# A change to a kernel

A Trainium2 kernel in raw Bass. Each change is traced through the code before it is run; then its result is given, and at the end why.

## The inputs

From the reference program:

~~~python
kernel_name = 'mk_seq_preln_d1_jaxref_r4_0d9228'
~~~

The reference program's inputs, by name, type and shape:

~~~text
L0_attn_x: float32 [2, 2048, 256]
L0_attn_Wq: float32 [256, 256]
L0_attn_bq: float32 [256]
L0_attn_Wk: float32 [256, 256]
L0_attn_bk: float32 [256]
L0_attn_Wv: float32 [256, 256]
L0_attn_bv: float32 [256]
L0_attn_Wo: float32 [256, 256]
L0_attn_bo: float32 [256]
L0_attn_nrope_freq: float32 [1]
L0_ffn_gate_w: float32 [8, 256]
L0_ffn_w_up: float32 [8, 768, 256]
L0_ffn_w_down: float32 [8, 256, 384]
L0_ffn_sg_gate: float32 [384, 256]
L0_ffn_sg_up: float32 [384, 256]
L0_ffn_sg_down: float32 [256, 384]
~~~

## The kernel

This version passes the check below. Parts that the changes do not touch are left out, as marked.

~~~python
import concourse.bass as bass
from concourse import mybir
from contextlib import ExitStack
import numpy as np
def add_ffn_kernel(nc, x, wq, bq, wk, bk, wv, bv, wo, bo, freq, gate_t, experts, out):
    F32, F16, I32, U32 = mybir.dt.float32, mybir.dt.float16, mybir.dt.int32, mybir.dt.uint32
    ALU, ACT, AX = mybir.AluOpType, mybir.ActivationFunctionType, mybir.AxisListType
    ds = bass.ds
    P = 128
    N, D = x.shape
    B, H, HD = 2, 4, 64
    T = N // B
    NT, TB = N // P, T // P
    KD = D // P
    QB = 512
    NQ = T // QB
    NK = T // P
    HP = H // 2
    NBLK = B * NQ * HP
# ... lines 20 to 26 stand in the diff
    UPW = KD * 2 * FF
    DNW = 3 * D
    EARLY = 6
# ... lines 30 to 36 stand in the diff
    ROT = 2.0 * np.pi / (T - 1)
    ctx = ExitStack()
    with ctx:
        def sb(name, shape, dt):
            return ctx.enter_context(nc.sbuf_tensor(name, shape, dt))
        def sem(name):
            return ctx.enter_context(nc.semaphore(name))
        UP16 = EARLY * UPW * 2
        QK16 = H * T
        wide = sb("wide", [P, UP16 + 4 * QK16 + 2 * TB * D], F16)
# ... lines 47 to 53 stand in the diff
        Q2 = wide[:, UP16 + 3 * QK16:UP16 + 4 * QK16].rearrange("p (h t) -> p h t", h=H)
        V = wide[:, UP16 + 4 * QK16:].bitcast(F32).rearrange("p (t d) -> p t d", t=TB)
        xres = sb("xres", [P, NT, D], F32)
        ring = sb("ring", [P, 4 * 2 * QB], F32)
        Pr = ring[:, :].rearrange("p (s h q) -> p s h q", s=4, h=2)
        accp = sb("accp", [P, 2, QB], F32)
        accd = sb("accd", [P, 2, QB], F32)
        pvraw = sb("pvraw", [P, QB], F32)
        recip = sb("recip", [P, QB], F32)
        OT = sb("OT", [P, HP, QB], F32)
        stage = sb("stage", [P, 2, CH], F32)
        wqkv = sb("wqkv", [P, 2, KD, 3 * D], F16)
        wo_sb = sb("wo_sb", [P, KD, D], F32)
        bias = sb("bias", [P, 3 * D], F32)
        bo_sb = sb("bo_sb", [P, D], F32)
        cos = sb("cos", [P, TB, RH], F32)
        sin = sb("sin", [P, TB, RH], F32)
        mt = sb("mt", [P, 2 * QB // P, P], F16)
        mx = sb("mx", [P, 2 * QB // P, T // 512], F32)
        m8 = sb("m8", [P, 2 * QB // P], F32)
        idf = sb("idf", [P, P], F32)
        idh = sb("idh", [P, P], F16)
        ones = sb("ones", [P, HD], F32)
        stats = sb("stats", [P, NT, 6], F32)
        mean = sb("mean", [P, NT], F32)
        dm = sb("dm", [P, TB], F32)
        var = sb("var", [P, TB], F32)
        rstd = sb("rstd", [P, NT], F32)
# ... lines 82 to 87 stand in the diff
        xn = [slot(0, s, D) for s in range(2)]
        xh = [slot(512, s, D).bitcast(F16).rearrange("p (a d) -> p a d", a=2) for s in range(2)]
        xT = [slot(1024, s, D).bitcast(F16).rearrange("p (a c) -> p a c", a=4) for s in range(2)]
        qk = [slot(1536, s, 2 * D) for s in range(2)]
        ra = slot(2560, 0, 256).rearrange("p (h c j) -> p h c j", h=2 * H, c=2)
# ... lines 93 to 99 stand in the diff
        iot = sb("iot", [P, SLOT_TILES + 16 + 8], F32)
# ... lines 101 to 108 stand in the diff
        def half(i):
            return banks[i].bitcast(F16)
        def spair(s):
            return psum[:, 2 * s:2 * s + 2, :]
        xtp = [half(4 + s)[:, 0:512].rearrange("p (a c) -> p a c", a=4) for s in range(2)]
        q1ps = half(6)[:, 0:512].rearrange("p (h c) -> p h c", h=H)
        qlps = half(6)[0:HD, 512:1024].rearrange("p (h c) -> p h c", h=H)
        kps = half(7)[:, 0:512].rearrange("p (h c) -> p h c", h=H)
        mtps = half(7).rearrange("p (h c) -> p h c", h=2)
        pvps = banks[6]
        def upc(m, part):
            return w_up[:, ds(m * (4 * FF) + part * 2 * FF, 2 * FF)]
        x_in = [sem(f"x_in{b}") for b in range(B)]; f_in = sem("f_in"); w_in = sem("w_in"); b_in = sem("b_in"); k_in = sem("k_in")
        pset = sem("pset"); dset = sem("dset"); aset = sem("aset"); ln_ready = sem("ln_ready")
        dch = sem("dch"); sums_done = sem("sums_done"); mom = sem("mom"); root = sem("root")
        xn_ready = sem("xn_ready"); xhi_ready = sem("xhi_ready"); xlo_ready = sem("xlo_ready")
        xtp_ready = sem("xtp_ready"); xt_ready = sem("xt_ready")
        qkv_ready = sem("qkv_ready"); qk_ready = sem("qk_ready"); v_ready = sem("v_ready")
        ra_ready = sem("ra_ready"); rope_done = sem("rope_done")
        hi_done = sem("hi_done"); qlo_done = sem("qlo_done"); tr_q = sem("tr_q"); tr_k = sem("tr_k")
        q_stored = sem("q_stored"); k_stored = sem("k_stored")
        a_ready = sem("a_ready"); max_done = sem("max_done"); m8_done = sem("m8_done")
        negm = sem("negm"); mT_ready = sem("mT_ready"); mrow = sem("mrow")
        s_ready = sem("s_ready"); exp_done = sem("exp_done"); pv_done = sem("pv_done")
        pacc = sem("pacc"); dacc = sem("dacc"); accp_free = sem("accp_free")
# ... lines 134 to 148 stand in the diff
            return not (isinstance(k, int) and k < 2)
        def schedule(e, b, *stages):
            def tick(k):
                for ahead, stage_ in stages:
                    if 0 <= k + ahead < TB:
                        stage_(b, k + ahead, (k + ahead) % 2)
            for k in range(-NORM, 0):
                tick(k)
            with e.Fori(0, (TB - NORM) // 2) as i:
                for j in range(2):
                    for ahead, stage_ in stages:
                        stage_(b, i * 2 + j + ahead, (j + ahead) % 2)
            for k in range((TB - NORM) // 2 * 2, TB):
                tick(k)
        def row_sums(dve, t):
            nc.vector.bn_stats(stats[:, ds(t, 1), :].rearrange("p a n -> p (a n)"),
                               xres[:, ds(t, 1), :].rearrange("p a d -> p (a d)")).then_inc(sums_done, 1)
        def moments(dve, t, c):
            st, mu, va = stats[:, ds(t, TB), :], mean[:, ds(t, TB)], var[:, :]
# ... lines 168 to 182 left out
        def moments_end(dve, t, c):
# ... lines 184 to 186 left out
            nc.vector.tensor_copy(rstd[:, ds(t, TB)], var[:, :]).then_inc(root, 1)
# ... lines 188 to 192 left out
        def blocks(e, b, prologue, block, last):
            n = b * (NQ * HP)
            prologue(n, b)
            block(n, b, 0, 0, (0, 1), False, None)
            with e.Fori(0, NQ - 1) as q:
                m = b * (2 * NQ - 2) + q * 2
                block(n + q * 2 + 1, b, q, 1, (q + 1, 0), False, m)
                block(n + q * 2 + 2, b, q + 1, 0, (q + 1, 1), True, m + 1)
            block(n + 2 * NQ - 1, b, NQ - 1, 1, None, False, None)
            last(n, b)
        block_ = nc.Block()
        block_.__enter__()
        @block_.sync
        def _(sp):
            for c in range(4):
                sp.dma_start(xres[:, 8 * c:8 * c + 8, :],
                             x[c * 1024:(c + 1) * 1024, :].rearrange("(t p) d -> p t d", p=P)).then_inc(x_in[c // 2], 16)
            for i, w in enumerate((wq, wk, wv)):
# ... lines 211 to 223 stand in the diff
                    sp.wait_ge(wl_done, i * 2 + j + 1)
                    sp.dma_start(stage[:, j, :], experts[:, ds((i * 2 + j + 2) * CH, CH)]).then_inc(st_in[j], 16)
        @block_.gpsimd
        def _(pool):
            pool.memset(idf[:, :], 0.0).then_inc(pset, 1)
            pool.memset(idh[:, :], 0.0).then_inc(pset, 1)
            pool.iota(jpos[:, 0:RH], pattern=[[1, RH]], base=0, channel_multiplier=0,
                      allow_small_or_imprecise_dtypes=True).then_inc(pset, 1)
            pool.iota(jpos[:, RH:RH + TB], pattern=[[P, TB]], base=0, channel_multiplier=1,
                      allow_small_or_imprecise_dtypes=True).then_inc(pset, 1)
            pool.wait_ge(pset, 4)
            for m in (idf, idh):
                pool.affine_select(out=m[:, :], in_=m[:, :], compare_op=ALU.not_equal, fill=1.0,
                                   base=0, pattern=[[-1, P]], channel_multiplier=1).then_inc(pset, 1)
            pool.memset(ones[:, :], 1.0).then_inc(pset, 1)
            pool.memset(mt[:, :, :].rearrange("p a c -> p (a c)").bitcast(U32), 0).then_inc(pset, 1)
            pool.wait_ge(pset, 8)
            pool.memset(K2[HD:P, :, :].rearrange("p a c -> p (a c)").bitcast(U32), 0).then_inc(pset, 1)
            pool.memset(Q2[HD:P, :, :].rearrange("p a c -> p (a c)").bitcast(U32), 0).then_inc(pset, 1)
            pool.wait_ge(pset, 10)
# ... lines 244 to 256 stand in the diff
            for ahead in (rope_done, pacc):
                pool.sem_inc(ahead, AHEAD)
            def none(b, k, s):
                pass
            def rope(b, k, s):
                g = b * TB + k
                X = qk[s].rearrange("p (h c j) -> p h c j", h=2 * H, c=4)[:, :, 2:4, :]
                cb = cos[:, ds(k, 1), :].unsqueeze(2).broadcast_to([P, 2 * H, 2, RH])
                sbb = sin[:, ds(k, 1), :].unsqueeze(2).broadcast_to([P, 2 * H, 2, RH])
                pool.wait_ge(qk_ready, g + 1)
                pool.wait_ge(rope_done, (g) * 2 + AHEAD)
                pool.tensor_tensor(ra, X, cb, ALU.mult).then_inc(ra_ready, 1)
                pool.tensor_tensor(rb, X, sbb, ALU.mult).then_inc(ra_ready, 1)
                pool.wait_ge(ra_ready, (g + 1) * 2)
                pool.tensor_tensor(X[:, :, 0, :], ra[:, :, 0, :], rb[:, :, 1, :], ALU.subtract).then_inc(rope_done, 1)
                pool.tensor_tensor(X[:, :, 1, :], ra[:, :, 1, :], rb[:, :, 0, :], ALU.add).then_inc(rope_done, 1)
            def prologue(n, b):
                pool.wait_ge(xn_ready, b * TB + TB)
                bo4 = bo_sb[:, :].unsqueeze(1).broadcast_to([P, 4, D])
                for c in range(4):
                    xs = xres[:, ds(b * TB + 4 * c, 4), :]
                    pool.tensor_tensor(xs, xs, bo4, ALU.add).then_inc(bo_added, 1)
            def block(n, b, q, hp, nxt, add, m):
                pool.wait_ge(accp_free, n + 1)
                for j in range(1, 13):
                    pool.wait_ge(exp_done, n * NK + j + 1)
                    if j == 1:
                        pool.tensor_tensor(accp[:, :, :], Pr[:, 0, :, :], Pr[:, 1, :, :], ALU.add).then_inc(pacc, 1)
                    else:
                        pool.wait_ge(pacc, n * 12 + j - 1 + AHEAD)
                        pool.tensor_tensor(accp[:, :, :], accp[:, :, :], Pr[:, j % 4, :, :], ALU.add).then_inc(pacc, 1)
# ... lines 288 to 290 left out
            with pool.Fori(0, B) as b:
# ... lines 292 to 294 left out
        def _(act):
            for ahead in (q_stored, pv_copied):
                act.sem_inc(ahead, AHEAD)
            act.dma_start(sm[:, 0:1], freq.rearrange("(a n) -> a n", a=1).broadcast_to([P, 1])).then_inc(f_in, 16)
            for i, v in enumerate((bq, bk, bv)):
                act.dma_start(bias[:, i * D:(i + 1) * D],
                              v.rearrange("(a n) -> a n", a=1).broadcast_to([P, D])).then_inc(b_in, 16)
            act.dma_start(bo_sb[:, :], bo.rearrange("(a n) -> a n", a=1).broadcast_to([P, D])).then_inc(b_in, 16)
# ... lines 303 to 327 left out
            def s3(b, k, s):
# ... lines 329 to 332 left out
                nc.scalar.activation(qtok[s].rearrange("p h (a c) -> p h a c", a=2),
                                     qv.unsqueeze(2).broadcast_to([P, H, 2, HD]), ACT.Copy).then_inc(hi_done, 1)
                nc.scalar.activation(ktok[s][:, :, 0:HD], kv, ACT.Copy).then_inc(hi_done, 1)
            def s3b(b, k, s):
                g = b * TB + k
                act.wait_ge(tr_q, g + 1)
                nc.scalar.activation(Q1[:, :, ds(k * P, P)], q1ps, ACT.Copy).then_inc(q_stored, 1)
                nc.scalar.activation(Q2[0:HD, :, ds(k * P, P)], qlps, ACT.Copy).then_inc(q_stored, 1)
            def none(*a):
                pass
            def block(n, b, q, hp, nxt, add, m):
                for kt in range(NK):
# ... lines 345 to 354 left out
                    if kt == 5 and m is not None:
                        act.wait_ge(st_in[1 - hp], b * ((NQ - 1) * 16) + (q + (hp == 1)) * 16)
                        nc.scalar.activation(upc(m, 0), stage[:, 1 - hp, :], ACT.Copy, scale=XS_).then_inc(wh_done, 1)
# ... lines 358 to 360 left out
            with act.Fori(0, B) as b:
# ... lines 362 to 364 left out
        def _(dve):
# ... lines 366 to 375 left out
            dve.wait_ge(pset, 4)
            link(nc.vector.tensor_scalar(jpos[:, 0:RH], jpos[:, 0:RH], sm[:, 5:6], None, ALU.mult))
            dve.wait_ge(aset, 3)
            link(nc.vector.tensor_tensor(ang, jpos[:, RH:RH + TB].unsqueeze(2).broadcast_to([P, TB, RH]),
                                         jpos[:, 0:RH].unsqueeze(1).broadcast_to([P, TB, RH]), ALU.mult))
# ... lines 381 to 399 left out
            nc.vector.sem_inc(dacc, 3)
            for ahead in (ot_ready, recip_done, k_stored, wo_added):
                dve.sem_inc(ahead, AHEAD)
            def s1(b, k, s):
# ... lines 404 to 406 left out
                nc.vector.tensor_scalar(xn[s], xres[:, ds(g, 1), :].rearrange("p a d -> p (a d)"),
                                        mean[:, ds(g, 1)], rstd[:, ds(g, 1)], ALU.subtract, ALU.mult).then_inc(xn_ready, 1)
# ... lines 409 to 412 left out
            def s2(b, k, s):
# ... lines 414 to 419 left out
                nc.vector.scalar_tensor_tensor(out=V[:, ds(k, 1), :].rearrange("p a d -> p (a d)"),
# ... lines 421 to 429 left out
            def s3b(b, k, s):
                g = b * TB + k
                dve.wait_ge(tr_k, g + 1)
                nc.vector.tensor_copy(K1[:, :, ds(k * P, P)], kps).then_inc(k_stored, 1)
                nc.vector.tensor_copy(K2[0:HD, :, ds(k * P, P)], kps[0:HD]).then_inc(k_stored, 1)
# ... lines 435 to 437 left out
            def max_col(n):
# ... lines 439 to 441 left out
                nc.vector.tensor_scalar(mt[:, :, HD:HD + 1], m8[:, :].unsqueeze(2), -1.0, None, ALU.mult).then_inc(negm, 1)
            def max_row(n, b, q, hp):
                dve.wait_ge(mT_ready, n + 1)
                nc.vector.tensor_copy(Q2[HD:HD + 1, 2 * hp:2 * hp + 2, ds(q * QB, QB)], mtps[HD:HD + 1]).then_inc(mrow, 1)
# ... lines 446 to 452 left out
            def add_out(b, q, r):
                dve.wait_ge(wo_ready, (b * NQ + q) * 2 + r + 1)
                xs = xres[:, ds(b * TB + q * 4 + 2 * r, 2), :]
                nc.vector.tensor_tensor(xs, banks[7][:, :].rearrange("p (a d) -> p a d", a=2), xs, ALU.add).then_inc(wo_added, 1)
# ... lines 457 to 461 left out
            def block(n, b, q, hp, nxt, add, m):
                for kt in range(NK):
# ... lines 464 to 484 left out
                    if kt == 12 and m is not None:
                        dve.wait_ge(wh_done, m + 1)
                        nc.vector.scalar_tensor_tensor(out=upc(m, 1), in0=stage[:, 1 - hp, :], scalar=XS_, in1=upc(m, 0),
                                                       op0=ALU.mult, op1=ALU.subtract).then_inc(wl_done, 1)
                    if kt == 14:
# ... lines 490 to 493 left out
                        nc.vector.tensor_tensor(accd[:, :, :], accd[:, :, :], accp[:, :, :], ALU.add).then_inc(dacc, 1)
                        dve.wait_ge(dacc, n * 3 + 5)
                        nc.vector.sem_inc(accp_free, 1)
                dve.wait_ge(exp_done, n * NK + 16)
                nc.vector.tensor_tensor(accd[:, :, :], accd[:, :, :], Pr[:, 3, :, :], ALU.add).then_inc(dacc, 1)
            def last(n, b):
                for j in range(4):
                    reciprocals(n + 8, j)
                normed(n + 8, 1)
                moments(dve, b * -TB + TB, b + 1)
                add_out(b, NQ - 1, 0)
                moments_end(dve, b * -TB + TB, b + 1)
                add_out(b, NQ - 1, 1)
            with dve.Fori(0, B) as b:
                schedule(dve, b, (NORM, s1), (SPLIT, s1b), (PROJ, s2), (STORE, s3b), (SPLITQK, s3))
                blocks(dve, b, prologue, block, last)
# ... lines 510 to 516 stand in the diff
                g = b * TB + k
                pe.wait_ge(xlo_ready, g + 1)
                if reused(k):
                    pe.wait_ge(xt_ready, g - 1)
                for a in range(4):
                    m = nc.tensor.transpose(xtp[s][:, a, :], xh[s][:, a // 2, (a % 2) * P:(a % 2 + 1) * P], idh[:, :])
                m.then_inc(xtp_ready, 1)
            def s2(b, k, s):
                g = b * TB + k
                pe.wait_ge(xt_ready, g + 1)
                if reused(k):
                    pe.wait_ge(v_ready, g - 1)
                parts = [(xp, wp, c) for xp, wp in ((0, 0), (0, 1), (1, 0)) for c in range(KD)]
                for o, (bank, lo, hi) in enumerate(((2 * s, 0, 2 * D), (2 * s + 1, 2 * D, 3 * D))):
                    for j, (xp, wp, c) in enumerate(parts):
                        m = nc.tensor.matmul(banks[bank][:, 0:hi - lo], xT[s][:, 2 * xp + c, :], wqkv[:, wp, c, lo:hi],
# ... lines 533 to 547 left out
            def a_mm(n, q, hp, a):
# ... lines 549 to 552 left out
                nc.tensor.matmul(banks[4 + a % 2][:, :], Q1[:, h, ds(q * QB + qt * P, P)], K1[:, h, kc * 512:(kc + 1) * 512],
# ... lines 554 to 559 left out
            def scores(n, q, hp, kt, between=None):
                for hh in range(2):
# ... lines 562 to 565 left out
                    nc.tensor.matmul(o, K1[:, h, kt * P:(kt + 1) * P], Q1[:, h, ds(q * QB, QB)], start=True, stop=False)
                    m = nc.tensor.matmul(o, K2[:, h, kt * P:(kt + 1) * P], Q2[:, h, ds(q * QB, QB)], start=False, stop=True)
# ... lines 568 to 636 left out
            with pe.Fori(0, B) as b:
# ... lines 638 to 640 left out
        xn2 = [accp[:, s // 2, s % 2 * D:(s % 2 + 1) * D] for s in range(4)]
        xf = [accd[:, s // 2, s % 2 * D:(s % 2 + 1) * D].rearrange("p (k c) -> p k c", k=KD) for s in range(4)]
        st_w = [stage[:, 0, :], stage[:, 1, :], ring[:, 0:CH], ring[:, CH:2 * CH]]
        spare = [stage[:, :, :].rearrange("p a n -> p (a n)"), OT[:, :, :].rearrange("p a n -> p (a n)"),
                 wqkv[:, :, :, :].rearrange("p a k n -> p (a k n)").bitcast(F32)]
        def col(i, n=NT * 8, o=0):
# ... lines 647 to 650 left out
        i8 = col(1).bitcast(U32).rearrange("p (t e) -> p t e", e=8)
        i8f = col(2, NT * 2).rearrange("p (t k) -> p t k", k=2)
        oh = [col(3 + k).rearrange("p (t e) -> p t e", e=8) for k in range(2)]
        m16 = col(5, 128).bitcast(F16)
# ... lines 655 to 662 left out
        posf = col(13, NT * 2).rearrange("p (k t) -> p k t", k=2)
        tcmp = col(14, SLOT_TILES * 7).rearrange("p (j e) -> p j e", e=7)
        dif = col(13, 32, 64)
        edif = col(13, 32, 96)
        one = col(13, 32, 128)
        exf = col(13, SLOT_TILES, 160)
# ... lines 669 to 671 left out
        def dnc(e, part):
            return w_dn[:, ds(e * (2 * DNW), 2 * DNW)].rearrange("p (k a d) -> p k a d", k=3, a=2)[:, :, part, :]
        def source(d):
            return NE * UPW + d * DNW
        def flow(e, stages, early=None, weights=None, middle=None, rest=None):
            def tick(k, j):
                for ahead, stage_ in stages:
                    if not isinstance(k, int) or 0 <= k + ahead < NT:
# ... lines 680 to 684 left out
            with e.Fori(0, TB // 4 - 1) as i:
# ... lines 686 to 693 left out
            with e.Fori(0, TB // 4) as i:
                for j in range(4):
                    tick(i * 4 + (TB - 4 + j), j)
            for k in range(NT - 4, NT):
# ... lines 698 to 705 left out
        def _(sp):
            def piece(i, j):
                o = i * (2 * CH) + (2 * EARLY + j) * CH if j < 2 else i * (2 * DNW) + source(j - 2)
                sp.dma_start(st_w[j], experts[:, ds(o, CH)]).then_inc(w2_in[j], 16)
            for j in range(4):
                piece(0, j)
            with sp.Fori(0, LATE // 2 - 1) as i:
                for j in range(4):
                    sp.wait_ge(w2l, i * 4 + (j + 1))
                    piece(i + 1, j)
            for j in range(NE - LATE):
                sp.wait_ge(w2l, 2 * LATE - 4 + j + 1)
                sp.dma_start(st_w[j], experts[:, source(LATE + j):source(LATE + j + 1)]).then_inc(w2_in[j], 16)
        @prep.gpsimd
        def _(pool):
            def low(t, s):
                pool.wait_ge(hi2, t + 1)
                pool.tensor_tensor(xs[:, ds(t, 1), D:2 * D], xn2[s].unsqueeze(1), xs[:, ds(t, 1), 0:D],
# ... lines 724 to 726 left out
        def _(act):
            act.sem_inc(xf_ready, 4)
            def high(t, s):
                act.wait_ge(xn2_ready, t + 1)
                nc.scalar.activation(xs[:, ds(t, 1), 0:D], xn2[s].unsqueeze(1), ACT.Copy).then_inc(hi2, 1)
# ... lines 732 to 749 left out
        def _(pe):
            pe.sem_inc(lg_ready, 4)
            pe.wait_ge(g_in, 16)
# ... lines 753 to 758 left out
            def logits(t, s):
                pe.wait_ge(xf_ready, t + 5)
                for c in range(KD):
                    m = nc.tensor.matmul(banks[4][:, ds(t * 8, 8)], xf[s][:, c, :], gate[:, c, :], start=(c == 0), stop=(c == KD - 1))
# ... lines 763 to 765 left out
        def _(dve):
            def norm(t, s):
# ... lines 768 to 770 left out
                nc.vector.tensor_scalar(xn2[s], xres[:, ds(t, 1), :].rearrange("p a d -> p (a d)"),
                                        mean[:, ds(t, 1)], rstd[:, ds(t, 1)], ALU.subtract, ALU.mult).then_inc(xn2_ready, 1)
            def split(dst_low, dst_high, src, c):
                dve.wait_ge(w2h, c)
                nc.vector.scalar_tensor_tensor(out=dst_low, in0=src, scalar=XS_, in1=dst_high,
# ... lines 776 to 781 left out
                    split(dnc(d, 1), dnc(d, 0), st_w[j].rearrange("p (k d) -> p k d", k=3), i * 4 + (j + 1))
            def middle():
                moments(dve, TB, 3)
                moments_end(dve, TB, 3)
            def rest():
                for j in range(NE - LATE):
                    split(dnc(LATE + j, 1), dnc(LATE + j, 0), st_w[j].rearrange("p (k d) -> p k d", k=3), 2 * LATE + j + 1)
                dve.wait_ge(lg_ready, NT + 4)
                nc.vector.tensor_copy(lg, banks[4][:, 0:NT * 8].rearrange("p (t e) -> p t e", e=8)).then_inc(lg_kept, 1)
            flow(dve, [(4, norm)], early=lambda t: row_sums(dve, t + TB), weights=weights, middle=middle, rest=rest)
        prep.__exit__(None, None, None)
        def part(base, s, n):
            return ring[:, base + s * n:base + (s + 1) * n]
        XT = [part(0, s, 512).bitcast(F16).rearrange("p (a c t) -> p a c t", a=2, c=KD) for s in range(2)]
        SG = [part(1024, s, MT) for s in range(2)]
# ... lines 797 to 805 stand in the diff
                return t0 + i, (c0 + j) % 2, c0 + i
            def step(i, j, more=True, before=True):
                up(*at(i, j), (lambda: load(*at(i + 1, j + 1))) if more else None,
                   (lambda: (down(*at(i - 1, j - 1)), evac(*at(i - 1, j - 1)))) if before else None)
# ... lines 810 to 815 stand in the diff
                    for j in range(2):
                        step(i * 2 + (j + 2), j)
            for k in range(2 * pairs + 2, n):
                step(k, k, more=k < n - 1)
                if also:
                    also(k)
            down(*at(n - 1, n - 1)), evac(*at(n - 1, n - 1))
        def fs(s, f):
            return (s + f) % 2
        nothing = lambda *a: None
        moe = nc.Block()
# ... lines 827 to 868 stand in the diff
                    nc.scalar.activation(XT[s], half(4 + s).rearrange("p (a c t) -> p a c t", a=2, c=KD), ACT.Copy).then_inc(xte, 1)
                def up(t, s, c, mid, late_):
                    for f in range(3):
                        act.wait_ge(g_ready, c * 3 + f + 1)
                        nc.scalar.activation(SG[fs(s, f)], banks[fs(s, f)][:, 0:MT], ACT.Silu, scale=1.0 / XS_).then_inc(silu, 1)
                        act.wait_ge(h_ready, c * 3 + f + 1)
                        nc.scalar.activation(HH[s][:, f, :], HF[fs(s, f)], ACT.Copy).then_inc(hh_ready, 1)
                        if f == 0 and mid:
                            mid()
                        if f == 1 and late_:
                            late_()
                def evac(t, s, c):
# ... lines 881 to 890 stand in the diff
            tiles(act, *make(True), 0, 0, S1)
            tiles(act, *make(False), 0, S1, RT)
            tiles(act, *make(True), S1, S1 + RT, ST - S1)
        @moe.vector
        def _(dve):
            chain = [0]
            def link(ins):
                chain[0] += 1
                ins.then_inc(rch, 1)
                dve.wait_ge(rch, chain[0])
            dve.wait_ge(lg_kept, 1)
            for t in range(NT):
                nc.vector.max(v8[:, t, :], lg[:, t, :]).then_inc(top_v, 1)
            dve.wait_ge(top_v, NT)
            for t in range(NT):
                nc.vector.max_index(i8[:, t, :], v8[:, t, :], lg[:, t, :]).then_inc(top_i, 1)
            link(nc.vector.tensor_tensor(dif, v8[:, :, 1], v8[:, :, 0], ALU.subtract))
            dve.wait_ge(top_i, NT)
            link(nc.vector.tensor_copy(i8f, i8[:, :, 0:2]))
            for k in range(2):
                link(nc.vector.tensor_tensor(oh[k], iot[:, 0:8].unsqueeze(1).broadcast_to([P, NT, 8]),
                                             i8f[:, :, k:k + 1].broadcast_to([P, NT, 8]), ALU.is_equal))
# ... lines 913 to 915 left out
            link(nc.vector.tensor_copy(tot, banks[7][:, 0:NT * 8].rearrange("p (t e) -> p e t", e=8)))
            for e in range(8):
                link(nc.vector.tensor_tensor_scan(inc[:, e, :], one, tot[:, e, :], 0.0, ALU.mult, ALU.add))
            link(nc.vector.tensor_tensor(cmp, inc[:, :, NT - 1:NT].broadcast_to([P, 8, 16]),
                                         iot[:, SLOT_TILES:SLOT_TILES + 16].unsqueeze(1).broadcast_to([P, 8, 16]), ALU.is_gt))
# ... lines 921 to 923 left out
            link(nc.vector.tensor_scalar(start, start, float(MT), None, ALU.mult))
            link(nc.vector.tensor_tensor(inc, inc, tot, ALU.subtract))
            link(nc.vector.tensor_tensor(inc, inc, start.unsqueeze(2).broadcast_to([P, 8, NT]), ALU.add))
            link(nc.vector.tensor_tensor(off, banks[6][:, 0:NT * 8].rearrange("p (t e) -> p t e", e=8),
# ... lines 928 to 931 left out
            link(nc.vector.tensor_copy(pos[:, :, :], posf))
            dve.sem_inc(placed, 1)
            link(nc.vector.tensor_tensor(tcmp, iot[:, 0:SLOT_TILES].unsqueeze(2).broadcast_to([P, SLOT_TILES, 7]),
                                         endt[:, 0:7].unsqueeze(1).broadcast_to([P, SLOT_TILES, 7]), ALU.is_ge))
# ... lines 936 to 940 left out
            link(nc.vector.tensor_scalar(wts[:, 0, :], dif, XS_ ** -2, None, ALU.mult))
            link(nc.vector.tensor_tensor(wts[:, 1, :], edif, wts[:, 0, :], ALU.mult))
            dve.sem_inc(routed, 1)
            def make(shared):
                def up(t, s, c, mid, late_):
                    for f in range(3):
                        dve.wait_ge(silu, c * 3 + f + 1)
                        dve.wait_ge(u_ready, c * 3 + f + 1)
                        nc.vector.tensor_tensor(HF[fs(s, f)], banks[2 + fs(s, f)][:, 0:MT], SG[fs(s, f)], ALU.mult).then_inc(h_ready, 1)
                        dve.wait_ge(hh_ready, c * 3 + f + 1)
                        nc.vector.tensor_tensor(HL[s][:, f, :], HF[fs(s, f)], HH[s][:, f, :], ALU.subtract).then_inc(hl_ready, 1)
                        if f == 1 and late_:
                            late_()
                def evac(t, s, c):
                    if not shared:
                        return
                    dve.wait_ge(y_ready, c + 1)
                    x2 = xres[:, ds(t * 2, 2), :].rearrange("p u d -> p (u d)")
# ... lines 959 to 983 stand in the diff
                def expert(t):
                    return NE - 1 if shared else pe.value_load(exid[0:1, ds(t, 1)], min_val=0, max_val=NE - 2)
                def load(t, s, c):
                    if not shared:
                        pe.wait_ge(xr_in[s], t * 8 + (16 - 8 * s))
                    if not (isinstance(c, int) and c < 2):
                        pe.wait_ge(xte, c - 1)
# ... lines 991 to 997 stand in the diff
                    m.then_inc(xtT, 1)
                def up(t, s, c, mid, late_):
                    pe.wait_ge(xte, c + 1)
                    e = expert(t)
                    for f in range(3):
                        for gu, sm_ in ((0, g_ready), (1, u_ready)):
                            b_ = banks[2 * gu + fs(s, f)][:, 0:MT]
                            if not (isinstance(c, int) and c * 3 + f < 2):
                                pe.wait_ge((silu, h_ready)[gu], c * 3 + (f - 1))
                            j = 0
                            for wp, xp in ((0, 0), (0, 1), (1, 0)):
                                for ch in range(KD):
                                    o = ch * 4 * FF + wp * 2 * FF + gu * FF + f * P
                                    m = nc.tensor.matmul(b_, w_up[:, ds(e * (2 * UPW) + o, P)], XT[s][:, xp, ch, :],
                                                         start=(j == 0), stop=(j == 5))
# ... lines 1013 to 1018 left out
                def down(t, s, c):
                    e = expert(t)
                    pe.wait_ge(hl_ready, c * 3 + 3)
                    if not (isinstance(c, int) and c < 2):
                        pe.wait_ge(y_read, c - 1)
                    for u in range(2):
                        j = 0
                        for f in range(3):
                            for hp_, wp in ((0, 0), (0, 1), (1, 0)):
                                hx = (HH, HL)[hp_][s]
                                m = nc.tensor.matmul(banks[6 + s][:, u * D:(u + 1) * D], hx[:, f, u * P:(u + 1) * P],
                                                     w_dn[:, ds(e * (2 * DNW) + (f * 2 + wp) * D, D)], start=(j == 0), stop=(j == 8))
# ... lines 1031 to 1034 left out
            nc.tensor.matmul(banks[6][:, 0:NT * 8], tri[:, :], m16, start=True, stop=True)
            nc.tensor.matmul(banks[7][:, 0:NT * 8], oneh[:, :], m16, start=True, stop=True).then_inc(cnt, 1)
            tiles(pe, *make(True), 0, 0, S1)
            pe.wait_ge(routed, 1)
            tiles(pe, *make(False), 0, S1, RT)
            tiles(pe, *make(True), S1, S1 + RT, ST - S1)
        moe.__exit__(None, None, None)
_INS = ["x", "wq", "bq", "wk", "bk", "wv", "bv", "wo", "bo", "freq", "gate_t", "experts"]
def kernel(L0_attn_x, L0_attn_Wq, L0_attn_bq, L0_attn_Wk, L0_attn_bk, L0_attn_Wv, L0_attn_bv, L0_attn_Wo, L0_attn_bo,
# ... lines 1044 to 1049 left out
    D, P = x.shape[-1], 128
# ... lines 1051 to 1060 left out
    for name in _INS:
        a = _np.ascontiguousarray(given[name])
        arrays[f"in_{name}"] = a
        args.append(nc.dram_tensor(f"in_{name}", a.shape, _mybir.dt.from_np(a.dtype), kind="ExternalInput").ap())
    args.append(nc.dram_tensor("out_rows", (x.size // D, D), _mybir.dt.float32, kind="ExternalOutput").ap())
# ... lines 1066 to 1068 left out
~~~

## The check

Each version is built for the chip and then run in the instruction-level simulator with its race detector on. The run must end, and the outputs must be finite and agree with the reference within bounds. A version can fail by a data race, a semaphore race, a deadlock, NaN or inf, wrong values, a read of memory that it has not written, or a refusal by the build. The simulator fills memory that was never written with NaN and refuses most reads of bytes that still belong to an earlier tile. The race detector takes semaphore waits and drains, with what follows from them, as order. Queue order serves between TensorE's matmuls and transposes, except in the row-tile case below; on another engine it does not order a compute instruction's write after an earlier compute instruction's read, whatever the distance. It also counts as data races, when nothing orders them, two engines on one PSUM bank and 32-partition quadrant, reads included; two matmuls from different row tiles of one tiling mode into one bank and quadrant; and two Pool instructions in which different Q7 cores both read or both write the same 16 partitions, the cores being counted from each operand's start partition. A wait on an engine's compute instruction covers its earlier compute instructions. Most reads of SBUF or PSUM bytes last written under another tensor's name are refused, padding included.

## Change 1, to the kernel above

~~~diff
--- before.py
+++ after.py
@@ -20,7 +20,8 @@
     RH = HD // 4
     EPS = 1e-5
     AHEAD = 1
-    GS = 16
+    ROW = 2 + 2 * D
+    GS = 4
     WS = 16.0
     XS_ = 32.0
     NE, FF = 9, 384
@@ -30,7 +31,7 @@
     CH = 2 * FF
     MT = 256
     SHARED_TILES = N // MT
-    S1 = 8
+    S1 = 10
     SLOT_TILES = 2 * N // MT + 7
     SDT = (10000.0 - (1.0 - 17 / 100.0) * 10000.0) * 2.0
     MINB = (1.0 - 17 / 100.0) * 10000.0
@@ -47,7 +48,8 @@
         UPC, DNC = NE * UPW * 2, NE * DNW * 2
         w_up = wide[:, 0:UPC]
         w_dn = wide[:, UPC:UPC + DNC]
-        xs = wide[:, UPC + DNC:UPC + DNC + NT * 2 * D].rearrange("p (t n) -> p t n", t=NT)
+        xrow = wide[:, UPC + DNC:UPC + DNC + NT * ROW].rearrange("p (t n) -> p t n", t=NT)
+        xs = xrow[:, :, 2:ROW]
         K1 = wide[:, UP16:UP16 + QK16].rearrange("p (h t) -> p h t", h=H)
         K2 = wide[:, UP16 + QK16:UP16 + 2 * QK16].rearrange("p (h t) -> p h t", h=H)
         Q1 = wide[:, UP16 + 2 * QK16:UP16 + 3 * QK16].rearrange("p (h t) -> p h t", h=H)
@@ -82,6 +84,7 @@
         sm = sb("sm", [P, 8], F32)
         jpos = sb("jpos", [P, RH + TB], F32)
         ang = stage[:, 0, 0:TB * RH].rearrange("p (t j) -> p t j", t=TB)
+        empty_ids = stage[:, 1, 0:SLOT_TILES * MT // P]
         wst = ring[:, 0:KD * 3 * D].rearrange("p (k n) -> p k n", k=KD)
         def slot(base, s, n):
             return ring[:, base + s * n:base + (s + 1) * n]
@@ -93,7 +96,8 @@
         rb = slot(2816, 0, 256).rearrange("p (h c j) -> p h c j", h=2 * H, c=2)
         qtok = [slot(3072, s, 256).bitcast(F16).rearrange("p (h c) -> p h c", h=H) for s in range(2)]
         ktok = [slot(3584, s, 256).bitcast(F16).rearrange("p (h c) -> p h c", h=H) for s in range(2)]
-        zt = sb("zt", [P, 2 * D], F16)
+        zt = sb("zt", [P, ROW], F16)
+        ids = sb("ids", [P, 2, 2], U32)
         gate = sb("gate", [P, KD, 8], F32)
         tri = sb("tri", [P, P], F16)
         oneh = sb("oneh", [P, P], F16)
@@ -101,8 +105,8 @@
         pos = sb("pos", [P, 2, NT], U32)
         wts = sb("wts", [P, 2, NT], F32)
         exid = sb("exid", [P, SLOT_TILES], I32)
-        slots = nc.dram_tensor("slots", (SLOT_TILES * MT, 2 * D), F16, kind="Internal").ap()
-        ydram = nc.dram_tensor("ydram", (SLOT_TILES * MT, D), F32, kind="Internal").ap()
+        slots = nc.dram_tensor("slots", (SLOT_TILES * MT, ROW), F16, kind="Internal").ap()
+        ytok = nc.dram_tensor("ytok", (2 * N + SLOT_TILES * MT, D), F32, kind="Internal").ap()
         qlo = [accp[:, s, 0:128].bitcast(F16).rearrange("p (h c) -> p h c", h=H) for s in range(2)]
         psum = ctx.enter_context(nc.psum_tensor("psum", [P, 8, 512], F32))
         banks = [psum[:, i, :] for i in range(8)]
@@ -134,15 +138,15 @@
         den_ready = sem("den_ready"); recip_done = sem("recip_done"); pv_copied = sem("pv_copied")
         ot_ready = sem("ot_ready"); wo_ready = sem("wo_ready"); wo_added = sem("wo_added")
         bo_added = sem("bo_added"); st_in = [sem(f"st_in{s}") for s in range(2)]; wh_done = sem("wh_done"); wl_done = sem("wl_done")
-        z_out = sem("z_out"); done = sem("done"); g_in = sem("g_in")
+        z_out = sem("z_out"); e_out = sem("e_out"); done = sem("done"); g_in = sem("g_in")
         st2 = sem("st2"); rs2 = sem("rs2"); xn2_ready = sem("xn2_ready"); hi2 = sem("hi2"); lo2 = sem("lo2")
         t2_ready = sem("t2_ready"); xf_ready = sem("xf_ready"); lg_ready = sem("lg_ready"); top_v = sem("top_v")
         top_i = sem("top_i"); lg_kept = sem("lg_kept"); rch = sem("rch"); cnt_in = sem("cnt_in"); cnt = sem("cnt"); ew = sem("ew")
         placed = sem("placed"); routed = sem("routed"); w2_in = [sem(f"w2_in{s}") for s in range(4)]; w2h = sem("w2h"); w2l = sem("w2l")
-        scat = sem("scat"); xr_in = [sem(f"xr_in{s}") for s in range(2)]; xtT = sem("xtT"); xte = sem("xte")
+        scat = [sem(f"scat{h}") for h in range(2)]; xr_in = [sem(f"xr_in{s}") for s in range(2)]; xtT = sem("xtT"); xte = sem("xte")
         g_ready = sem("g_ready"); u_ready = sem("u_ready"); silu = sem("silu"); h_ready = sem("h_ready")
         hh_ready = sem("hh_ready"); hl_ready = sem("hl_ready"); y_ready = sem("y_ready"); y_read = sem("y_read")
-        y_out = [sem(f"y_out{s}") for s in range(2)]; gat = [sem(f"gat{s}") for s in range(GS)]
+        y_out = [sem(f"y_out{s}") for s in range(2)]; gat = [sem(f"gat{s}") for s in range(GS)]; ids_set = sem("ids_set"); ids_kept = sem("ids_kept")
         comb1 = sem("comb1"); comb2 = sem("comb2")
         NORM, SPLIT, TURNX, PROJ, SPLITQK, STORE = 5, 4, 3, 2, 1, 0
         def reused(k):
@@ -211,13 +215,18 @@
                 sp.dma_start(wst[:, :, i * D:(i + 1) * D], w.rearrange("(k p) n -> p k n", p=P)).then_inc(w_in, 16)
             sp.dma_start(wo_sb[:, :, :], wo.rearrange("(k p) n -> p k n", p=P)).then_inc(k_in, 16)
             sp.dma_start(gate[:, :, :], gate_t.rearrange("(k p) e -> p k e", p=P)).then_inc(g_in, 16)
-            sp.wait_ge(pset, 12)
+            sp.wait_ge(pset, 13)
             zrows = slots.rearrange("(c n p) d -> c p n d", p=P, n=13)
             for c in range(SLOT_TILES * MT // P // 13):
-                sp.dma_start(zrows[c], zt[:, :].unsqueeze(1).broadcast_to([P, 13, 2 * D])).then_inc(z_out, 16)
+                sp.dma_start(zrows[c], zt[:, :].unsqueeze(1).broadcast_to([P, 13, ROW])).then_inc(z_out, 16)
+            sp.wait_ge(z_out, 16 * 6)
+            sp.dma_start(slots[:, 0:2].rearrange("(c p) n -> p c n", p=P),
+                         empty_ids.bitcast(F16).rearrange("p (c n) -> p c n", n=2)).then_inc(e_out, 16)
             for i in range(2):
                 if i == 0:
                     sp.wait_ge(dch, 8)
+                else:
+                    sp.wait_ge(e_out, 16)
                 sp.dma_start(stage[:, i, :], experts[:, i * CH:(i + 1) * CH]).then_inc(st_in[i], 16)
             with sp.Fori(0, EARLY - 1) as i:
                 for j in range(2):
@@ -244,13 +253,15 @@
             pool.memset(K2[HD:HD + 1, :, :].rearrange("p a c -> p (a c)"), 1.0).then_inc(pset, 1)
             pool.wait_ge(pset, 11)
             pool.memset(zt[:, :].bitcast(U32), 0).then_inc(pset, 1)
+            pool.iota(empty_ids, pattern=[[P, SLOT_TILES * MT // P]], base=2 * N, channel_multiplier=1,
+                      allow_small_or_imprecise_dtypes=True).then_inc(pset, 1)
             pool.memset(tri[:, :], 1.0).then_inc(pset, 1)
             pool.memset(oneh[:, :], 1.0).then_inc(pset, 1)
             pool.iota(iot[:, 0:SLOT_TILES], pattern=[[1, SLOT_TILES]], base=0, channel_multiplier=0,
                       allow_small_or_imprecise_dtypes=True).then_inc(pset, 1)
             pool.iota(iot[:, SLOT_TILES:SLOT_TILES + 16], pattern=[[MT, 16]], base=0, channel_multiplier=0,
                       allow_small_or_imprecise_dtypes=True).then_inc(pset, 1)
-            pool.wait_ge(pset, 16)
+            pool.wait_ge(pset, 17)
             pool.affine_select(out=tri[:, :], in_=tri[:, :], compare_op=ALU.is_gt, fill=0.0,
                                base=0, pattern=[[1, P]], channel_multiplier=-1).then_inc(pset, 1)
             pool.sem_inc(accp_free, 1)
@@ -510,7 +521,7 @@
         @block_.tensor
         def _(pe):
             pe.sem_inc(den_ready, AHEAD)
-            pe.wait_ge(pset, 17)
+            pe.wait_ge(pset, 18)
             pe.wait_ge(ln_ready, 1)
             pe.wait_ge(k_in, 16)
             def s1(b, k, s):
@@ -797,9 +808,11 @@
         HF = [part(1536, s, MT) for s in range(2)]
         HH = [part(2048, s, 384).bitcast(F16).rearrange("p (f t) -> p f t", f=3) for s in range(2)]
         HL = [part(2816, s, 384).bitcast(F16).rearrange("p (f t) -> p f t", f=3) for s in range(2)]
-        xr = [accp[:, s, :].bitcast(F16).rearrange("p (u n) -> p u n", u=2) for s in range(2)]
+        xr = [stage[:, :, :].rearrange("p a n -> p (a n)").bitcast(F16)[:, s * 2 * ROW:(s + 1) * 2 * ROW]
+              .rearrange("p (u n) -> p u n", u=2) for s in range(2)]
         ys = [accd[:, s, :].rearrange("p (u d) -> p u d", u=2) for s in range(2)]
-        gbuf = wide[:, UPC + DNC:UPC + DNC + GS * 2 * D].bitcast(F32)[:, 0:GS * D].rearrange("p (s d) -> p s d", s=GS)
+        gbuf = [wide[:, UPC + DNC + s * 8 * D:UPC + DNC + (s + 1) * 8 * D].bitcast(F32)
+                .rearrange("p (t k d) -> p t k d", t=2, k=2) for s in range(GS)]
         ST, RT = SHARED_TILES, SLOT_TILES
         def tiles(e, load, up, down, evac, t0, c0, n, also=None):
             def at(i, j):
@@ -810,6 +823,8 @@
             load(*at(0, 0))
             step(0, 0, before=False)
             step(1, 1)
+            if also:
+                also(1)
             pairs = 0 if also else (n - 3) // 2
             if pairs:
                 with e.Fori(0, pairs) as i:
@@ -827,42 +842,73 @@
         moe.__enter__()
         @moe.sync
         def _(sp):
-            sp.wait_ge(scat, 16 * 2 * NT)
+            for h in range(2):
+                sp.wait_ge(scat[h], 16 * 2 * (NT // 2))
             for j in range(2):
                 sp.dma_start(xr[j], slots[j * MT:(j + 1) * MT, :].rearrange("(u p) n -> p u n", p=P)).then_inc(xr_in[j], 16)
             def rows_in(i, j):
-                sp.wait_ge(xtT, i * 2 + (S1 + j + 1))
+                sp.wait_ge(ids_kept, i * 2 + (j + 1))
                 sp.dma_start(xr[j], slots[ds((i * 2 + j + 2) * MT, MT), :].rearrange("(u p) n -> p u n", p=P)).then_inc(xr_in[j], 16)
             with sp.Fori(0, RT // 2 - 1) as i:
                 rows_in(i, 0), rows_in(i, 1)
             rows_in(RT // 2 - 1, 0)
-            for c in range(8):
-                sp.wait_ge(comb2, 4 * c + 4)
-                sp.dma_start(out[c * 512:(c + 1) * 512, :].rearrange("(t p) d -> p t d", p=P),
-                             xres[:, 4 * c:4 * c + 4, :]).then_inc(done, 16)
-            sp.wait_ge(done, 128)
+            sp.wait_ge(xtT, S1 + RT)
+            for s in range(2):
+                sp.wait_ge(y_out[s], 32 * ((RT + 1 - s) // 2))
+            for c in range(ST + GS):
+                if c >= GS:
+                    g = c - GS
+                    sp.wait_ge(comb2, 2 * g + 2)
+                    sp.dma_start(out[g * MT:(g + 1) * MT, :].rearrange("(t p) d -> p t d", p=P),
+                                 xres[:, 2 * g:2 * g + 2, :]).then_inc(done, 16)
+                if c < ST:
+                    sp.dma_start(gbuf[c % GS], ytok[c * 2 * MT:(c + 1) * 2 * MT, :]
+                                 .rearrange("(t p k) d -> p t k d", p=P, k=2)).then_inc(gat[c % GS], 16)
+            sp.wait_ge(done, 16 * ST)
         @moe.gpsimd
         def _(pool):
-            pool.wait_ge(placed, 1)
-            pool.wait_ge(z_out, 16 * 6)
-            for t in range(NT):
-                for k in range(2):
-                    pool.indirect_dma_start(out=slots, out_offset=bass.IndirectOffsetOnAxis(ap=pos[:, k, t:t + 1], axis=0),
-                                            in_=xs[:, t, :], in_offset=None).then_inc(scat, 16)
-            pool.wait_ge(xte, S1 + RT)
-            pool.wait_ge(y_out[0], 16 * (RT // 2 + RT % 2) + 16)
-            pool.wait_ge(y_out[1], 16 * (RT // 2) + 16)
-            for t in range(NT):
-                for k in range(2):
-                    i = 2 * t + k
-                    if i >= GS:
-                        pool.wait_ge(comb1 if k == 0 else comb2, (i - GS) // 2 + 1)
-                    pool.indirect_dma_start(out=gbuf[:, i % GS, :], out_offset=None, in_=ydram,
-                                            in_offset=bass.IndirectOffsetOnAxis(ap=pos[:, k, t:t + 1], axis=0)).then_inc(gat[i % GS], 16)
+            pool.wait_ge(e_out, 16)
+            ids_of = wide[:, UPC + DNC:UPC + DNC + NT * ROW].bitcast(F32).rearrange("p (t n) -> p t n", t=NT)[:, :, 0]
+            TH = NT // 2
+            for k in range(2):
+                for h in range(2):
+                    if k:
+                        pool.wait_ge(scat[h], 16 * TH)
+                    pool.iota(ids_of[:, h * TH:(h + 1) * TH], pattern=[[2 * P, TH]], base=h * TH * 2 * P + k,
+                              channel_multiplier=2, allow_small_or_imprecise_dtypes=True).then_inc(ids_set, 1)
+                    pool.wait_ge(ids_set, 2 * k + h + 1)
+                    if k == 0 and h == 0:
+                        pool.wait_ge(placed, 1)
+                    for t in range(h * TH, (h + 1) * TH):
+                        pool.indirect_dma_start(out=slots, out_offset=bass.IndirectOffsetOnAxis(ap=pos[:, k, t:t + 1], axis=0),
+                                                in_=xrow[:, t, :], in_offset=None).then_inc(scat[h], 16)
+            def keep_ids(t, s, loads, stores):
+                pool.wait_ge(xtT, t + (S1 + 1))
+                pool.wait_ge(xr_in[s], loads)
+                if stores is not None:
+                    pool.wait_ge(y_out[s], stores)
+                pool.tensor_tensor(ids[:, s, :].unsqueeze(2), xr[s][:, :, 0:2].bitcast(F32),
+                                   zt[:, 0:4].bitcast(F32).unsqueeze(2), ALU.add).then_inc(ids_kept, 1)
+            def products_out(s):
+                for u in range(2):
+                    pool.indirect_dma_start(out=ytok, out_offset=bass.IndirectOffsetOnAxis(ap=ids[:, s, u:u + 1], axis=0),
+                                            in_=ys[s][:, u, :], in_offset=None).then_inc(y_out[s], 16)
+            def tile_out(t, s, loads, stores):
+                pool.wait_ge(y_read, t + (S1 + 1))
+                pool.wait_ge(ids_kept, t + 1)
+                keep_ids(t + 1, 1 - s, loads, stores)
+                products_out(s)
+            keep_ids(0, 0, 16, None)
+            tile_out(0, 0, 16, None)
+            with pool.Fori(0, RT // 2 - 1) as i:
+                for j in range(2):
+                    tile_out(i * 2 + (j + 1), 1 - j, i * 16 + 32, i * 32 + 32)
+            tile_out(RT - 2, 1, 16 * (RT // 2 + 1), 32 * (RT // 2))
+            pool.wait_ge(y_read, S1 + RT)
+            pool.wait_ge(ids_kept, RT)
+            products_out(0)
         @moe.scalar
         def _(act):
-            for s in range(2):
-                act.sem_inc(y_out[s], 16)
             def make(shared):
                 def load(t, s, c):
                     act.wait_ge(xtT, c + 1)
@@ -881,10 +927,8 @@
                     if shared:
                         return
                     act.wait_ge(y_ready, c + 1)
-                    act.wait_ge(y_out[s], t * 8 - 8 * s + 16)
+                    act.wait_ge(ids_kept, t + 1)
                     nc.scalar.activation(ys[s], banks[6 + s].rearrange("p (u d) -> p u d", u=2), ACT.Copy).then_inc(y_read, 1)
-                    act.wait_ge(y_read, c + 1)
-                    act.dma_start(ydram[ds(t * MT, MT), :].rearrange("(u p) d -> p u d", p=P), ys[s]).then_inc(y_out[s], 16)
                 return load, up, nothing, evac
             act.wait_ge(rch, 1)
             nc.scalar.activation(edif, dif, ACT.Exp).then_inc(ew, 1)
@@ -959,25 +1003,25 @@
                     nc.vector.scalar_tensor_tensor(out=x2, in0=banks[6 + s], scalar=XS_ ** -2, in1=x2,
                                                    op0=ALU.mult, op1=ALU.add).then_inc(y_read, 1)
                 return nothing, up, nothing, evac
-            def combine(i):
-                dve.wait_ge(y_read, S1 + RT if i < 2 * S1 // 4 else ST + RT)
-                for t in range(4 * i, 4 * i + 4):
-                    for k in range(2):
-                        g = 2 * t + k
-                        dve.wait_ge(gat[g % GS], 16 * (g // GS + 1))
+            def combine(g):
+                dve.wait_ge(y_read, S1 + RT if g < S1 else g + RT + 1)
+                dve.wait_ge(gat[g % GS], 16 * (g // GS + 1))
+                for k in range(2):
+                    for u in range(2):
+                        t = 2 * g + u
                         if k:
                             dve.wait_ge(comb1, t + 1)
-                        nc.vector.scalar_tensor_tensor(out=xres[:, t, :], in0=gbuf[:, g % GS, :], scalar=wts[:, k, t:t + 1],
+                        nc.vector.scalar_tensor_tensor(out=xres[:, t, :], in0=gbuf[g % GS][:, u, k, :], scalar=wts[:, k, t:t + 1],
                                                        in1=xres[:, t, :], op0=ALU.mult, op1=ALU.add).then_inc(comb2 if k else comb1, 1)
-            with_tile = {3: 0, 5: 1, 6: 2, 7: 3}
+            with_tile = {1: (0, 1), 2: (2, 3), 3: (4, 5, 6), 4: (7, 8), 5: (9, 10)}
             def beside(k):
-                if k in with_tile:
-                    combine(with_tile[k])
+                for g in with_tile.get(k, ()):
+                    combine(g)
             tiles(dve, *make(True), 0, 0, S1)
             tiles(dve, *make(False), 0, S1, RT)
             tiles(dve, *make(True), S1, S1 + RT, ST - S1, beside)
-            for i in range(len(with_tile), NT // 4):
-                combine(i)
+            for g in range(11, ST):
+                combine(g)
         @moe.tensor
         def _(pe):
             def make(shared):
@@ -991,7 +1035,7 @@
                     for a in range(2):
                         for ch in range(KD):
                             for u in range(2):
-                                src = xs[:, ds(t * 2 + u, 1), :].rearrange("p a n -> p (a n)") if shared else xr[s][:, u, :]
+                                src = xs[:, ds(t * 2 + u, 1), :].rearrange("p a n -> p (a n)") if shared else xr[s][:, u, 2:ROW]
                                 o = a * D + ch * P
                                 j = (a * KD + ch) * 2 + u
                                 m = nc.tensor.transpose(half(4 + s)[:, j * P:(j + 1) * P], src[:, o:o + P], idh[:, :])
~~~

### Trace

1. Hunks in order.
   - `ROW = 2 + 2 * D` = 514; `GS` 16→4; `S1` 8→10.
   - `xrow`/`xs` in `wide`: 4 bytes of id precede each row.
   - `empty_ids` in `stage[:, 1, 0:78]`; `zt` widened; new `ids`.
   - `slots` rows become 514 wide; `ytok` replaces `ydram`.
   - Semaphores: new `e_out`, `ids_set`, `ids_kept`; `scat` becomes two; `gat` becomes four.
   - Sync writes empty ids; `pset` thresholds rise by one.
   - `xr` moves from `accp` to `stage`; `gbuf` becomes four 4 KiB slots.
   - `tiles` gains `also(1)`.
   - Sync moe: per-tile gathers and outputs. Pool moe: ids, scatters, `keep_ids`, `products_out`.
   - ACT evac loses its DMA; DVE `combine` goes per 256 tokens; the PE source skips the id.

2. Space. `wide` has 18432 + 32768 + 8192 = 59392 fp16. `UPC + DNC` = 27648 + 13824 = 41472, plus 32·514 = 16448 gives 57920, which fits. SBUF in bytes: `wide` 118784, `xres` 32768, `ring` 16384, `accp`/`accd` 8192, `pvraw`/`recip` 4096, `OT` 4096, `stage` 6144, `wqkv` 6144, `wo_sb`/`bias`/`bo_sb` 6144, `cos`/`sin` 2048, `mt` 2048. With the smaller tensors, `zt` 1028 and `ids` 16, the sum is about 211.9 KB (211884). The Trainium skill gives about 208 KiB usable, so about 0.9 KB is left; rounding a few odd sizes up to 32 costs about 50 bytes.

3. `pset`: idf, idh (2), two iotas (4), selects (6), ones, mt (8), K2, Q2 (10), K2 row (11), zt (12), `empty_ids` (13), tri, oneh, iot, iot (17), select (18). The waits 13, 17 and 18 match. Waits on `pset` inside left-out lines cannot be checked.

4. Empty ids. Does a stage load overwrite them early? `stage[:, 1]` is loaded only after `sp.wait_ge(e_out, 16)`, and `ang` lies in row 0. The id write follows `z_out` 96 = 6 DMAs of 13·128 rows = 9984 rows. Pool later waits `e_out`, so scatters land after it.

5. Id bits. An id is an fp32 integer moved as two fp16 halves. Can a half be non-finite? Scattered ids are below 8192. For 4096–8191 the low half is `(v & 31) << 11`, whose exponent never fills. Empty ids reach 18175. For 8223 the low half is 31 << 10 = 0x7C00, an fp16 inf; for 16447 it is 63 << 9 = 0x7E00, an fp16 NaN. These patterns pass through plain DMAs only: the first id store and the row loads. The transposes read `xr[s][:, u, 2:ROW]`, and `keep_ids` reads them as fp32, where they are ordinary integers. No arithmetic sees the halves. Whether the simulator objects to such a pattern in an fp16 DMA is not printed; this remains a risk.

6. Scatter. Trip k=0, h=0: the iota writes column 0 of tiles 0–15, waits `ids_set` 1 and `placed`, then issues 16 scatters. At k=1, `scat[0]` ≥ 256 needs all sixteen to land before the ids change. Sync waits 512 on each. The id is 2·(128t+p)+k. The iota writes bytes 0–3 of a row while PE reads `xs`, from byte 4, so the bytes are disjoint.

7. `xr` in `stage`: 2·1028 fp16 covers fp32 0–1027. `spare` places scratch there too. Column 5 (`m16`) starts at 1280 if the columns run through `spare` in order, which the 273-wide `col(14)` suggests, but `col` is left out. The loads follow `scat`, hence `placed`, which is raised after the linked `pos` copy. The printed uses afterwards are `dif`, `edif` and `tcmp`, columns 13–14, and `endt`, which `tcmp` is built from. No conflict is visible.

8. Loads. `rows_in(i, j)` for tile 2i+j+2 waits `ids_kept` ≥ 2i+j+1. The `keep_ids` that reaches this count, for tile t = 2i+j, waited `xtT` ≥ t+11, so both PE and Pool have finished with `xr[j]`. Trips: tiles 2 and 3 first, 36 and 37 at i=17, then 38.

9. Pool counts. `keep_ids(0, 0, 16, None)`, then tile 1 with 16. Loop i=0, j=0 keeps tile 2 in slot 0: loads 32, stores 32, meaning tile 0's two scatters. At i=17, j=1 it keeps tile 37: loads 304 = 19·16, stores 576 = 18·32, and sends tile 36. Then tile 38: loads 320, stores 608 = 19·32. The final waits on sync are 640 and 608, equal to the totals. Each slot wait needs its complete count, so no partial completion can satisfy it.

10. Is `ys[s]` overwritten early? ACT waits `ids_kept` ≥ t+1, and for t ≥ 2 that keep waited for the slot's previous stores. This replaces the removed `y_out` wait and closes the reuse.

11. Deadlock? PE loads tile t+2 in the middle of step t+1, needing `ids_kept` of tile t. `tile_out(t-1)` issues that after `y_read` of t-1, which comes from PE's down in step t. It also needs `xtT` of t, from step t-1, and stores of t-2, already issued. The chain runs backwards in time, so no cycle exists.

12. `y_read` mixes ACT and DVE increments. DVE's evac at c=49 follows waits on `silu` of c=50, which ACT issues after its evac of c=48. At c=10, ACT's evac follows `h_ready` of c=11, after DVE's evac of c=9. The counts cannot swap.

13. Parity and loops: S1=10 is even, so routed slot t%2 agrees with Pool. n=10 gives 3 pairs, n=39 gives 18, n=6 gives 1, and DVE unrolls the last with `also`.

14. Gather. `gbuf` uses 8192 fp16 over tiles 0–15. `xtT` ≥ 49 ends every read of tiles 0–19, and later shared tiles use 20–31. Row c·512+t·256+2p+k matches the scattered id. Slot reuse waits `comb2` ≥ 2g+2, and all reads of tile g precede that increment on DVE.

15. `combine(g)`: g=0 waits 49; g=10 waits 50, met by the evac in DVE's step 1; g=15 waits 55, the total. `comb1` orders the second product after the first. `gat` values 16·(g//4+1) match. The `with_tile` lists plus 11–15 cover 0–15 once.

16. Operand legality: `ids` is U32, one index per partition; the fp32 view of `xr` starts on 4 bytes with step 257. Merging the size-one axis of sliced `xs` spans no second row, though the builder's handling is not printed. Pool's fp32-to-U32 add is exact at these sizes.

17. Weighing. Printed lines show no unordered access, bad count or wrong address. The riskiest new access is the reuse of `ids` and `ys`, closed by `act.wait_ge(ids_kept, t + 1)` and the stores wait in `keep_ids`. The chief remaining doubt is step 5's non-finite fp16 patterns in transit, then the `xs` axis merge. A pass is the likelier forecast.

Verdict before the run: it passes the check (chance of passing: 62 in 100).

### Result

The version was refused by the build.

~~~text
AssertionError: tensor_tensor on nc.gpsimd: an integer add needs in0, in1 and out of one dtype, got dt.float32, dt.float32 and dt.uint32 (neuron-cc: NCC_EBIR028 "Integer TensorTensor operation add requires matching dtypes for all operands"); convert first, or use nc.vector.tensor_tensor
  line 1110, in kernel: add_ffn_kernel(nc, *args)
  line 868, in add_ffn_kernel: @moe.gpsimd
  line 901, in _: keep_ids(0, 0, 16, None)
  line 890, in keep_ids: pool.tensor_tensor(ids[:, s, :].unsqueeze(2), xr[s][:, :, 0:2].bitcast(F32),
~~~

## Trying a fix

The build stops at the first `keep_ids(0, 0, 16, None)`. Its Pool add takes `xr[s][:, :, 0:2].bitcast(F32)` and `zt[:, 0:4].bitcast(F32)` but writes `ids`, declared U32. An integer output makes it an integer add, which needs one dtype for all three operands. Step 16 weighed only its exactness. The added `ids` line and the two F32 views set it off.

A repair has to give three U32 operands. Changing the views alone would turn fp32 bit patterns into row numbers, so both id iotas must also write integers, through int32 views of `ids_of` and `empty_ids`; nonnegative int32 and uint32 have the same bits. A conversion inside `keep_ids` would leave step 5's fp16 inf and NaN halves; integer ids avoid them.

~~~diff
--- before.py
+++ after.py
@@ -85,5 +85,5 @@
         jpos = sb("jpos", [P, RH + TB], F32)
         ang = stage[:, 0, 0:TB * RH].rearrange("p (t j) -> p t j", t=TB)
-        empty_ids = stage[:, 1, 0:SLOT_TILES * MT // P]
+        empty_ids = stage[:, 1, 0:SLOT_TILES * MT // P].bitcast(I32)
         wst = ring[:, 0:KD * 3 * D].rearrange("p (k n) -> p k n", k=KD)
         def slot(base, s, n):
@@ -869,5 +869,5 @@
         def _(pool):
             pool.wait_ge(e_out, 16)
-            ids_of = wide[:, UPC + DNC:UPC + DNC + NT * ROW].bitcast(F32).rearrange("p (t n) -> p t n", t=NT)[:, :, 0]
+            ids_of = wide[:, UPC + DNC:UPC + DNC + NT * ROW].bitcast(I32).rearrange("p (t n) -> p t n", t=NT)[:, :, 0]
             TH = NT // 2
             for k in range(2):
@@ -888,6 +888,6 @@
                 if stores is not None:
                     pool.wait_ge(y_out[s], stores)
-                pool.tensor_tensor(ids[:, s, :].unsqueeze(2), xr[s][:, :, 0:2].bitcast(F32),
-                                   zt[:, 0:4].bitcast(F32).unsqueeze(2), ALU.add).then_inc(ids_kept, 1)
+                pool.tensor_tensor(ids[:, s, :].unsqueeze(2), xr[s][:, :, 0:2].bitcast(U32),
+                                   zt[:, 0:4].bitcast(U32).unsqueeze(2), ALU.add).then_inc(ids_kept, 1)
             def products_out(s):
                 for u in range(2):
~~~

All three operands of the add are now U32, and both iotas supply integers. The largest id, 18175, is 0x46FF, so its low fp16 half is finite and its high half zero. Addresses, sizes and counts stay as traced. The new risk is the iota into an int32 view. A larger one is that the build stopped here, so later lines, the new indirect stores and the race checks have not yet been tried. A pass is somewhat likelier than not. Chance of passing: 62 in 100.

The patched version passed the check.

The run confirms that the three hunks together build and pass; it tested none alone, and the patched version was not run on a chip. The patch cures the fault, adds no order and gives up no part of the change. One phrase is too strong: "A repair has to give three U32 operands". The message also offers "convert first, or use nc.vector.tensor_tensor". No other printed Pool `tensor_tensor` writes an integer tile.

## Why change 1 failed

The deciding rule comes from the build: on Pool an integer add needs both inputs and the output of one dtype. The Trainium skill's GPSIMD Engine Reference supplies the companion fact, that an add whose operands all share one 32-bit integer dtype is exact there, which makes adding the zeros of `zt` an exact copy. Before the change no such add existed: ACT stored each tile's products to `ydram` by plain DMA, with no id to keep.

On a chip. The build refuses this version, so no program exists and nothing reaches a chip.

The trace in hindsight. Step 16 is wrong: "Pool's fp32-to-U32 add is exact at these sizes." It assumed that a Pool add may convert into an integer output and weighed only the size of the values, although it had named `ids` as U32 and the view of `xr` as fp32 in the same step. Step 17 then placed the chief doubt elsewhere.

Step 5's arithmetic holds: 8223 gives 0x7C00 and 16447 gives 0x7E00 in the low half. Whether such halves trouble the fp16 DMAs was not run, since the patched version does not have them: its largest id is 8192 + 9983 = 18175, below 0x7C00 = 31744. The `xs` axis merge doubted in steps 16 and 17 also stands in the patched version, which passed.

To carry over. When a change adds a Pool `tensor_tensor` add that touches an integer tile, compare the dtypes of both inputs and the output as bitcast. If the views change to integers, check that whatever wrote those bytes wrote integers too.
